# A change to a kernel

A Trainium2 kernel in raw Bass. Each change is traced through the code before it is run; then its result is given, and at the end why.

## The inputs

From the reference program:

~~~python
kernel_name = 'mk_adaln_d1_jaxref_r4_dd7f69'
_drawn_inputs = setup_inputs
def setup_inputs(seed: int=0):
    np.random.seed(seed)
    _w = jnp.asarray
    def _L0_attn_setup():
        import jax, jax.numpy as jnp
        import numpy as np
        BH = 32
        BW = 32
        key = jax.random.key(seed)
        k1, k2, k3, k4 = jax.random.split(key, 4)
        B, S, K, N = (2, 512, 1024, 1024)
        data = jax.random.normal(k1, (B, S, K), dtype=jnp.float32)
        weight = jax.random.normal(k2, (N, K), dtype=jnp.float32) * 0.02
        bias = jax.random.normal(k3, (N,), dtype=jnp.float32) * 0.02
        Nb, Kb = (N // BH, K // BW)
        block_on = jax.random.uniform(k4, (Nb, Kb)) < 0.3
        mask = jnp.repeat(jnp.repeat(block_on, BH, axis=0), BW, axis=1).astype(jnp.int32)
        return {'data': data, 'mask': mask, 'weight': weight, 'bias': bias}
    _L0_attn_in = _L0_attn_setup()
    def _L0_ffn_setup():
        import jax, jax.numpy as jnp
        import numpy as np
        D_MODEL = 1024
        D_FF = 2752
        def _dequant_matmul(x, w_int, s):
            w = w_int.astype(jnp.float32) * s
            return x @ w.T
        key = jax.random.key(seed)
        ks = jax.random.split(key, 7)
        x = jax.random.normal(ks[0], (4, 512, D_MODEL), dtype=jnp.float32)
        gate_w = jax.random.randint(ks[1], (D_FF, D_MODEL), -128, 128, dtype=jnp.int32)
        up_w = jax.random.randint(ks[2], (D_FF, D_MODEL), -128, 128, dtype=jnp.int32)
        down_w = jax.random.randint(ks[3], (D_MODEL, D_FF), -128, 128, dtype=jnp.int32)
        gate_s = jax.random.uniform(ks[4], (D_FF, 1), dtype=jnp.float32) * 0.01
        up_s = jax.random.uniform(ks[5], (D_FF, 1), dtype=jnp.float32) * 0.01
        down_s = jax.random.uniform(ks[6], (D_MODEL, 1), dtype=jnp.float32) * 0.01
        return {'x': x, 'gate_w': gate_w, 'gate_s': gate_s, 'up_w': up_w, 'up_s': up_s, 'down_w': down_w, 'down_s': down_s}
    _L0_ffn_in = _L0_ffn_setup()
    _L0_c = _w((lambda *s: np.random.randn(*s).astype(np.float32) * 0.05)(1, 1024))
    _L0_wmod = _w((lambda *s: np.random.randn(*s).astype(np.float32) * 0.05)(1024, 6 * 1024) * 1024 ** (-0.5))
    _d = {'L0_attn_data': _L0_attn_in['data'], 'L0_attn_mask': _L0_attn_in['mask'], 'L0_attn_weight': _L0_attn_in['weight'], 'L0_attn_bias': _L0_attn_in['bias'], 'L0_ffn_gate_w': _L0_ffn_in['gate_w'], 'L0_ffn_gate_s': _L0_ffn_in['gate_s'], 'L0_ffn_up_w': _L0_ffn_in['up_w'], 'L0_ffn_up_s': _L0_ffn_in['up_s'], 'L0_ffn_down_w': _L0_ffn_in['down_w'], 'L0_ffn_down_s': _L0_ffn_in['down_s'], 'L0_c': _L0_c, 'L0_wmod': _L0_wmod}
    _x0 = _d['L0_attn_data']
    _d['L0_attn_data'] = jax.random.normal(jax.random.fold_in(jax.random.key(seed), 1), (1, 2048, 1024), dtype=_x0.dtype)
    del _x0
    return _d
def setup_inputs(seed=0):
    import zlib
    import numpy as np
    out = dict(_drawn_inputs(seed))
    spreads = {}
    factors = {'L0_attn_bias': 7.937}
    for name, (base, spread) in spreads.items():
        noise = np.random.default_rng([zlib.crc32(name.encode()), seed]).standard_normal(out[name].shape)
        drawn = base * np.exp(spread * noise) if base else spread * noise
        out[name] = jnp.asarray(drawn.astype(out[name].dtype))
    for name, factor in factors.items():
        out[name] = (out[name] * factor).astype(out[name].dtype)
    return out
~~~

## The kernel

This version passes the check below. Parts that the changes do not touch are left out, as marked.

~~~python
from contextlib import ExitStack
import concourse.bass as bass
from concourse import mybir
F32 = mybir.dt.float32
F16 = mybir.dt.float16
I32 = mybir.dt.int32
ALU = mybir.AluOpType
ACT = mybir.ActivationFunctionType
AXX = mybir.AxisListType.X
P = 128
EPS = 1e-5
GATE_FLOOR = 0.25
def adaln_kernel(nc, data, mask, weight, bias, gate_w, gate_s, up_w, up_s, down_w, down_s, c_in, wmod, out):
    T, D = data.shape[1], data.shape[2]
    F = gate_w.shape[0]
    Q = 32
    A = P // Q
    KT = D // P
    KA = D // A
    NT = T // P
    H = 512
    FT = F // P
    FL = F - FT * P
    FA = FT * Q
    NF = FT + 1
    assert FL == P // 2 and NF % 2 == 0 and D == 2 * H and KA == KT * Q
    BT = H // P
    NB = T // H
    NQ = 4
    QB = D // Q // NQ
    FC = 3
    CF = FT // FC
    LO = 2048.0
    W_MAX = 128.0
    x_v = data.rearrange("o (n p) d -> (o n) p d", p=P)
    out_v = out.rearrange("o (n p) d -> (o n) p d", p=P)
    x1_d = nc.dram_tensor("x1_scratch", (NT, P, D), F32).ap()
    h_d = nc.dram_tensor("h_scratch", (NT, P, 2 * D), F16).ap()
    h_blk = h_d.rearrange("(b t) p e -> b p t e", t=BT)
    w_v = weight.rearrange("(q b j) (a k) -> q a j b k", q=NQ, j=Q, a=A)
    m_v = mask.rearrange("(q b j) (a k) -> q a j b k", q=NQ, j=Q, a=A)
# ... lines 42 to 46 left out
    with ExitStack() as ctx:
        ctx.enter_context(nc.allow_non_contiguous_dma(reason="the scales of the weights, once, 22 KB"))
        def sem(name):
            return ctx.enter_context(nc.semaphore(name))
        wgu = ctx.enter_context(nc.sbuf_tensor("wgu", [P, FT * 2 * D + D], F16))
        wgu_u = wgu[:, :].rearrange("p (u e) -> p u e", e=D)
        gbs = ctx.enter_context(nc.sbuf_tensor("gbs", [P, D], F32))
        small = ctx.enter_context(nc.sbuf_tensor("small", [P, 304], F32))
        WORK = nc.sbuf_bytes_remaining // 64 * 64
        work = ctx.enter_context(nc.sbuf_tensor("work", [P, WORK // 4], F32))
        top = [0, 0]
        def carve(phase, nbytes, dt=F32):
            o = top[phase]
            top[phase] = o + nbytes
            assert top[phase] <= WORK, (phase, top[phase], WORK)
            v = work[:, o // 4:(o + nbytes) // 4]
            return v if dt == F32 else v.bitcast(dt)
# ... lines 64 to 74 left out
        NS = 3
# ... lines 76 to 85 left out
        DC = A * CF * Q
# ... lines 87 to 89 left out
        wst = [pre[:, 2048 * k:2048 * (k + 1)] for k in range(2)]
        mst = [pre[:, 4096 + 2048 * k:4096 + 2048 * (k + 1)].bitcast(I32) for k in range(2)]
        NM = 3
        PIECE = KT * H
        mp = [pre[:, 8192 + PIECE * k:8192 + PIECE * (k + 1)] for k in range(NM)]
# ... lines 95 to 102 left out
        def cols(n):
            used[0] += n
            assert used[0] <= 304
            return small[:, used[0] - n:used[0]]
        cvec = cols(KT)
        csil = cols(KT)
        colm = cols(4 * KT)
        sgs = cols(NF)
        sus = cols(NF)
        msum = [cols(QB * KT) for _ in range(2)]
        bnst = [cols(12) for _ in range(2)]
        mv = [cols(2) for _ in range(2)]
        ve = [cols(1) for _ in range(2)]
        rstd = [cols(1) for _ in range(2)]
        mhalf = cols(1)
        eps = cols(1)
        one = cols(1)
        two = cols(1)
        bmx = cols(4)
        bma = cols(4)
        sc = cols(10)
        spare = cols(5)
        pA = ctx.enter_context(nc.psum_tensor("pA", [P, 4, H], F32))
        pB = ctx.enter_context(nc.psum_tensor("pB", [P, 4, H], F32))
        z1T, z2T = pB[:, 0:2, :], pB[:, 2:4, :]
        colp = pB[:, 2, 0:2 * KT]
        colp2 = pA[:, 3, 0:2 * KT]
        sump = pB[:, 3, 0:QB * KT]
        rowp = [pB[:, 2:4, :].rearrange("p h n -> p (h n)"),
                pB[:, 0:2, :].rearrange("p h n -> p (h n)")]
        consts_set = sem("consts_set")
        c_loaded = sem("c_loaded")
        silu_c_done = sem("silu_c_done")
        scales_loaded = sem("scales_loaded")
        bias_loaded = sem("bias_loaded")
        ds_loaded = sem("ds_loaded")
        piece_loaded = [sem(f"piece_loaded{k}") for k in range(NM)]
        dve_summed = sem("dve_summed")
        pool_summed = sem("pool_summed")
        piece_scaled = sem("piece_scaled")
        acc_used = sem("acc_used")
        cols2_copied = sem("cols2_copied")
        wm_loaded = [sem(f"wm_loaded{k}") for k in range(2)]
        mask_summed = sem("mask_summed")
        mask_total = sem("mask_total")
        mask_bits = sem("mask_bits")
        w_masked = sem("w_masked")
        w_turned = sem("w_turned")
        cols1_ready = sem("cols1_ready")
        cols2_ready = sem("cols2_ready")
        ga_ready = sem("ga_ready")
        gb_ready = sem("gb_ready")
        bounds_in = sem("bounds_in")
        bounds_out = sem("bounds_out")
        dve_step = sem("dve_step")
# ... lines 158 to 168 left out
        pair_free = sem("pair_free")
# ... lines 170 to 182 left out
        gu_done = sem("gu_done")
        silu_done = sem("silu_done")
        h2_done = sem("h2_done")
        h2hi_done = sem("h2hi_done")
        down_done = sem("down_done")
        down_read = sem("down_read")
        tmp_ready = sem("tmp_ready")
        scaled = sem("scaled")
        res_ready = sem("res_ready")
        x1_loaded = [sem(f"x1_loaded{k}") for k in range(4)]
        res_stored = [sem(f"res_stored{k}") for k in range(4)]
        PIECE_COUNT = [16 * (m // NM + 1) for m in range(12)]
        DVE_SUMMED = {0: 2, 1: 4, 2: 6, 3: 8, 4: 9, 5: 10, 6: 12, 8: 14, 10: 15}
        POOL_SUMMED = {7: 2, 9: 4, 11: 5}
        UNIT_INC = 16 * A
        ND = FC * (D // P) + 1
        primed = (h2_done, res_ready, dn_turned, dn_cast, down_read)
        PRIMED = 1
        NCONST = 12
        block = ctx.enter_context(nc.Block())
        class Tile:
            def __init__(self, j, o):
                self.j, self.o = j, o
                self.n, self.half, self.par = 2 * j + o, j + o // 2, o % 2
            def __add__(self, d):
                return Tile(self.j, self.o + d)
        LAST = NT - 1
        FIRST_LOOPED, PAIRS = 5, (NT - 8) // 2
        def static(t, lo, hi):
            return not isinstance(t.n, int) or lo <= t.n <= hi
        def each_tile(eng, step, first=0):
            for i in range(first, FIRST_LOOPED):
                step(Tile(0, i))
            with eng.Fori(0, PAIRS) as j:
                step(Tile(j, FIRST_LOOPED))
                step(Tile(j, FIRST_LOOPED + 1))
            for i in range(FIRST_LOOPED + 2 * PAIRS, NT + 1):
                step(Tile(0, i))
        def units(t):
            if static(t, 2, LAST):
                for s in range(NS):
                    r = NS * (t.o - 2) + s
                    yield s, 2 * NS * t.j + r, NS * t.j + r // 2, r % 2
            if not static(t, 0, LAST - 1) and static(t, 0, LAST):
                yield 0, NS * (NT - 2), FT, 0
        NU = 2 * FT + 1
        assert NS * (NT - 2) == 2 * FT
        def trailing(t):
            return {0: [], 1: [], 2: [], 3: [Tile(0, 0), Tile(0, 1)]}.get(t.n if isinstance(t.n, int) else None, [t + (-2)])
        def halves_of(v, h, src):
            if v in (2, 5):
                return [(acc[v][:, h * H:(h + 1) * H], src)]
            by_tile = acc[v].rearrange("p (c a i) -> p a c i", c=KT, a=A)
            return [(by_tile[:, 2 * h + k], src[:, k * KA:(k + 1) * KA].rearrange("p (c i) -> p c i", c=KT))
                    for k in range(A // 2)]
        def wait_summed(eng, m):
            if m in DVE_SUMMED:
                eng.wait_ge(dve_summed, DVE_SUMMED[m])
            else:
                eng.wait_ge(pool_summed, POOL_SUMMED[m])
        @block.sync
        def _(sp):
            def load_x(t):
                sp.dma_start(xt[t.par], x_v[t.n]).then_inc(x_loaded[t.par], 16)
            def load_piece(m):
                if m >= NM:
                    wait_summed(sp, m - NM)
                dst = mp[m % NM].rearrange("p (t n) -> p t n", t=KT)
                sp.dma_start(dst, mod_v[:, :, m * H:(m + 1) * H]).then_inc(piece_loaded[m % NM], 16)
            def load_units(t):
                for s, u, c, g in units(t):
                    if static(t, 3, NT):
                        sp.wait_ge(unit_turned, u - NS + 1)
                    dst = stg[s].rearrange("p (b k) -> p b k", b=A)
                    for a in range(A):
                        rows = slice(Q * a, Q * (a + 1))
                        if isinstance(c, int) and c == FT:
                            for gg in range(2):
                                sp.dma_start(dst[rows, 2 * gg:2 * gg + 2], gu_l[gg][a]).then_inc(unit_loaded[s], 16)
                        else:
                            sp.dma_start(dst[rows], gu_v[g][c, a]).then_inc(unit_loaded[s], 16)
            def load_quarter(q):
                if q >= 2:
                    sp.wait_ge(w_turned, q - 1)
                for a in range(A):
                    rows = slice(Q * a, Q * (a + 1))
                    sp.dma_start(mst[q % 2].rearrange("p (b k) -> p b k", b=QB)[rows], m_v[q, a])\
                      .then_inc(wm_loaded[q % 2], 16)
                    sp.dma_start(wst[q % 2].rearrange("p (b k) -> p b k", b=QB)[rows], w_v[q, a])\
                      .then_inc(wm_loaded[q % 2], 16)
            load_x(Tile(0, 0))
            load_piece(0)
            load_piece(1)
            load_x(Tile(0, 1))
            load_piece(2)
            load_piece(3)
            for q in range(NQ):
                load_quarter(q)
            load_piece(4)
            load_piece(5)
            for i in range(2):
                sp.wait_ge(x_copied, i + 1)
                sp.wait_ge(z_done[0], i + 1)
                load_x(Tile(0, i + 2))
            for m in range(6, 10):
                load_piece(m)
            def step(t):
                if static(t, 1, LAST - 3):
                    sp.wait_ge(z_done[0], t.n + 2)
                    sp.wait_ge(xg_ready, t.n + 2)
                    load_x(t + 3)
                if static(t, 1, LAST - 1):
                    load_units(t + 1)
                if isinstance(t.n, int) and t.n == 1:
                    load_piece(10)
                    load_piece(11)
            each_tile(sp, step, 1)
            sp.wait_ge(t_done[0], NT)
            sp.dma_start(ds, down_s.rearrange("n o -> o n").to_broadcast([P, D])).then_inc(ds_loaded, 16)
            def load_h(b):
                sp.dma_start(hT_in, h_blk[b].rearrange("p t e -> p t e")).then_inc(ht_loaded, 16)
# ... lines 304 to 309 left out
            def load_dn(v, dq, fq):
                sp.wait_ge(dn_turned, v + PRIMED)
                for a in range(A):
                    dst = dstg[Q * a:Q * (a + 1), 0:DC].rearrange("p (b k) -> p b k", b=A)
                    sp.dma_start(dst, dn_v[dq, fq, a]).then_inc(dn_loaded, 16)
# ... lines 315 to 322 left out
            G = 2 * BT
            def load_x1(b, g):
                if not isinstance(b, int) or b or g >= 4:
                    sp.wait_ge(res_stored[g % 4], 32 * b + 16 * (g // 4))
                sp.dma_start(io[g % 4], x1_d[BT * b + g // 2, :, (g % 2) * H:(g % 2 + 1) * H])\
                  .then_inc(x1_loaded[g % 4], 16)
            def store_block(b, last):
                for k in range(2):
                    sp.wait_ge(x1_stored[k], 16 * NT // 2)
# ... lines 332 to 351 left out
        def _(pool):
# ... lines 353 to 369 left out
            def link(*ins):
                for i in ins:
                    i.then_inc(pool_step, 1)
                steps[0] += len(ins)
                pool.wait_ge(pool_step, steps[0])
            def rstd_of(L, n):
                pool.wait_ge(mv_done[L], n + 1)
                pool.tensor_tensor(ve[L], mv[L][:, 1:2], eps, ALU.add).then_inc(ve_done[L], 1)
                pool.wait_ge(ve_done[L], n + 1)
                pool.tensor_tensor(rstd[L], ve[L], mhalf, ALU.pow).then_inc(rstd_done[L], 1)
            def add_bias(t):
                pool.wait_ge(x_loaded[t.par], 16 * t.half + 16)
                pool.tensor_tensor(xg[t.par], xt[t.par], gab, ALU.add).then_inc(xg_ready, 1)
            rstd_of(0, 0)
            pool.tensor_copy(xg[0], xt[0]).then_inc(x_copied, 1)
            rstd_of(0, 1)
            pool.tensor_copy(xg[1], xt[1]).then_inc(x_copied, 1)
            for q in range(NQ):
                pool.wait_ge(mask_bits, q + 1)
                w = wst[q % 2].rearrange("p (b i) -> p b i", i=Q)
                bits = msum[q % 2].rearrange("p (b o) -> p b o", o=1).to_broadcast([P, QB * KT, Q])
                pool.tensor_tensor(w, w, bits, ALU.mult).then_inc(w_masked, 1)
            def sum_right(v):
                pool.wait_ge(piece_scaled, v - 2)
                if v < 5:
                    pool.wait_ge(acc_used, v - 1)
                w = mp[(2 * v + 1) % NM].rearrange("p (t n) -> p t n", t=KT)
                n = KT // 2
                while n > 1:
                    link(pool.tensor_tensor(w[:, 0:n], w[:, 0:n], w[:, n:2 * n], ALU.add))
                    n //= 2
                for (dst, a), (_, b) in zip(halves_of(v, 1, w[:, 0]), halves_of(v, 1, w[:, 1])):
                    pool.tensor_tensor(dst, a, b, ALU.add).then_inc(pool_summed, 1)
            def lo_part(r):
                pool.wait_ge(hi_ready, r.n + 1)
                pool.tensor_tensor(hs[r.par][:, 1, :], hf, hs[r.par][:, 0, :], ALU.subtract).then_inc(lo_ready, 1)
                pool.wait_ge(lo_ready, r.n + 1)
                pool.dma_start(h_d[r.n], hs[r.par].rearrange("p s e -> p (s e)")).then_inc(h_stored[r.par], 16)
            def step(t):
                tile = t.n if isinstance(t.n, int) else None
                if tile == 3:
                    pool.wait_ge(bounds_in, 4)
                    pool.partition_all_reduce(bma, bmx, P, bass.bass_isa.ReduceOp.max).then_inc(bounds_out, 1)
                if static(t, 0, LAST - 2):
                    rstd_of(0, t.n + 2)
                if tile == 0:
                    pool.wait_ge(ga_ready, 1)
                    pool.wait_ge(x_copied, 2)
                    for i in range(2):
                        pool.tensor_tensor(xg[i], xg[i], gab, ALU.add).then_inc(xg_ready, 1)
                for r in trailing(t):
                    lo_part(r)
                if static(t, 0, LAST):
                    rstd_of(1, t.n)
                    pool.wait_ge(x1_ready, t.n + 1)
                if static(t, 0, LAST - 2):
                    add_bias(t + 2)
                if static(t, 0, LAST):
                    pool.dma_start(x1_d[t.n], x1[t.par]).then_inc(x1_stored[t.par], 16)
                if tile in (0, 1, 3):
                    sum_right({0: 3, 1: 4, 3: 5}[tile])
            each_tile(pool, step)
            lo_part(Tile(0, LAST))
            def finish(q, k, loaded):
                pool.wait_ge(down_read, q + 1 + PRIMED)
                pool.tensor_tensor(tmp, tmp, gbs[:, (k % 2) * H:(k % 2 + 1) * H], ALU.mult).then_inc(scaled, 1)
                pool.wait_ge(scaled, q + 1)
                pool.wait_ge(x1_loaded[k], loaded)
                pool.tensor_tensor(io[k], tmp, io[k], ALU.add).then_inc(res_ready, 1)
            pool.wait_ge(gb_ready, 1)
            with pool.Fori(0, 2 * NB) as r:
                for k in range(4):
                    finish(4 * r + k, k, 16 * r + 16)
        @block.scalar
        def _(act):
            act.wait_ge(consts_set, NCONST)
            act.dma_start(cvec, c_in.rearrange("o (p t) -> (o p) t", p=P)).then_inc(c_loaded, 16)
            act.wait_ge(c_loaded, 16)
            act.activation(csil, cvec, ACT.Silu).then_inc(silu_c_done, 1)
            wait_summed(act, 0)
            act.dma_start(gab, bias.rearrange("(o n) -> o n", o=1).to_broadcast([P, D])).then_inc(bias_loaded, 16)
            for s_in, s_col, r in ((gate_s, sgs, 0), (up_s, sus, P // 2)):
                for a in range(A):
                    src = s_in[FA * a:FA * (a + 1), :].rearrange("(c i) o -> i (c o)", i=Q)
                    act.dma_start(s_col[Q * a:Q * (a + 1), 0:FT], src).then_inc(scales_loaded, 16)
                act.dma_start(s_col[r:r + FL, FT:NF], s_in[FT * P:F, :]).then_inc(scales_loaded, 16)
            act.wait_ge(acc_used, 2)
            act.activation(colm[:, 0:KT], colp[:, 0:KT], ACT.Copy).then_inc(cols1_ready, 1)
            act.activation(colm[:, KT:2 * KT], colp[:, KT:2 * KT], ACT.Copy, bias=1.0).then_inc(cols1_ready, 1)
            act.wait_ge(cols1_ready, 2)
            def shift_scale(dst, src, L):
                for c in range(KT):
                    last = act.activation(dst[:, c, :], src[:, c, :], ACT.Identity,
                                          scale=colm[:, (2 * L + 1) * KT + c:(2 * L + 1) * KT + c + 1],
                                          bias=colm[:, 2 * L * KT + c:2 * L * KT + c + 1])
                return last
            z1T_c = z1T.rearrange("p h (c t) -> p (h c) t", t=P)
            z2T_c = z2T.rearrange("p h (c t) -> p (h c) t", t=P)
            hf_c = hf.rearrange("p (c t) -> p c t", c=KT)
            def turn_out(t):
                act.wait_ge(t_done[0], t.n + 1)
                if static(t, 2, NT):
                    act.wait_ge(attn_done, t.n - 1)
                shift_scale(hT1[t.par], z1T_c, 0).then_inc(hT1_ready, 1)
            turn_out(Tile(0, 0))
            def second_input(r):
                act.wait_ge(t_done[1], r.n + 1)
                if static(r, 1, NT):
                    act.wait_ge(lo_ready, r.n)
                shift_scale(hf_c, z2T_c, 1).then_inc(hf_ready, 1)
                act.wait_ge(hf_ready, r.n + 1)
                if static(r, 2, NT):
                    act.wait_ge(h_stored[r.par], 16 * r.half)
                act.activation(hs[r.par][:, 0, :], hf, ACT.Copy).then_inc(hi_ready, 1)
            def scale_right(v):
                m = 2 * v + 1
                act.wait_ge(piece_loaded[m % NM], PIECE_COUNT[m])
                w = mp[m % NM].rearrange("p (t n) -> p t n", t=KT)
                for t in range(KT):
                    last = act.activation(w[:, t], w[:, t], ACT.Copy, scale=csil[:, t:t + 1])
                last.then_inc(piece_scaled, 1)
            def step(t):
                tile = t.n if isinstance(t.n, int) else None
                if static(t, 0, LAST - 1):
                    turn_out(t + 1)
                if tile in (1, 2):
                    scale_right(tile + 2)
                if tile == 2:
                    act.wait_ge(w_turned, NQ)
                if tile == 3:
                    act.wait_ge(cols2_ready, 2)
                    second_input(Tile(0, 0))
                for s, u, c, g in units(t):
                    act.wait_ge(unit_turned, u + 1)
                    act.activation(wgu_u[:, 2 * c + g, :], trn[s], ACT.Copy).then_inc(unit_cast, 1)
                for r in trailing(t):
                    if tile != 3 or r.n:
                        second_input(r)
                if tile == 3:
                    scale_right(5)
                if tile == FIRST_LOOPED - 1:
                    wait_summed(act, 10)
                    wait_summed(act, 11)
            each_tile(act, step)
            def tile_out(n, c, k):
                act.wait_ge(gu_done, n + 1)
                act.wait_ge(h2_done, n + PRIMED)
                act.activation(silu, pA[:, 2 * k, :], ACT.Silu, scale=sgs[:, bass.ds(c, 1)]).then_inc(silu_done, 1)
                act.wait_ge(h2_done, n + 1 + PRIMED)
                act.activation(h2[:, 0, c, :], pA[:, 2 * k + 1, :], ACT.Copy, scale=1.0 / LO).then_inc(h2hi_done, 1)
            def last_tile_out(n):
                k, lo_h, up_h = 2 * ((NF - 1) % 2), slice(0, FL), slice(FL, P)
                act.wait_ge(gu_done, n + 1)
                act.wait_ge(h2_done, n + PRIMED)
                act.activation(silu[up_h], pA[lo_h, k, :], ACT.Silu, scale=sgs[lo_h, FT:NF]).then_inc(silu_done, 1)
                act.wait_ge(h2_done, n + 1 + PRIMED)
                act.activation(h2[lo_h, 0, FT, :], pA[up_h, k, :], ACT.Copy, scale=1.0 / LO)
                act.activation(h2[up_h, 0, FT, :], pA[up_h, k, :], ACT.Copy, scale=1.0 / LO).then_inc(h2hi_done, 1)
            def dn_out(v, dq, fq):
                act.wait_ge(dn_turned, v + 1 + PRIMED)
                dst = wd[:, CF * fq:CF * (fq + 1), bass.ds(P * dq, P)]
                act.activation(dst, dtrn[:, 0:DC].rearrange("p (c d) -> p c d", c=CF), ACT.Copy).then_inc(dn_cast, 1)
            def last_dn_out():
                act.wait_ge(dn_turned, ND + PRIMED)
                act.activation(wd[0:FL, FT, :], dtrn[0:FL, :], ACT.Copy)
                act.activation(wd[FL:P, FT, :], dtrn[FL:P, :], ACT.Copy, scale=1.0 / LO).then_inc(dn_cast, 1)
            def out_half(q, k):
                act.wait_ge(down_done, q + 1)
                act.wait_ge(res_ready, q + PRIMED)
                act.activation(tmp, pB[:, 2 * k, :], ACT.Copy).then_inc(tmp_ready, 1)
            def down_out(b):
                with act.Fori(0, BT) as ts:
                    for k in range(2):
                        out_half(2 * BT * b + 2 * ts + k, k)
# ... lines 544 to 569 left out
        def _(pe):
            def transpose(L, t):
                z, dst, taken = ((z1, z1T, hT1_ready), (z2, z2T, hf_ready))[L]
                zc = z.rearrange("p (c k) -> p c k", c=KT)
                pe.wait_ge(z_done[L], t.n + 1)
                if static(t, 1, NT):
                    pe.wait_ge(taken, t.n)
                for c in range(KT):
                    last = pe.transpose(dst[:, c // 4, (c % 4) * P:(c % 4 + 1) * P], zc[:, c], ident)
                last.then_inc(t_done[L], 1)
            def attend(t, h):
                if h == 0:
                    pe.wait_ge(hT1_ready, t.n + 1)
                    if static(t, 2, NT):
                        pe.wait_ge(pair_free, t.n - 1)
                for c in range(KT):
                    last = pe.matmul(pA[:, 2 * t.par + h, :], hT1[t.par][:, c, :], wT[:, c, h * H:(h + 1) * H],
                                     start=(c == 0), stop=(c == KT - 1))
                if h == 1:
                    last.then_inc(attn_done, 1)
            def columns(v, dst):
                for h in range(2):
                    wait_summed(pe, 2 * v + h)
                for c in range(KT):
                    last = pe.matmul(dst[:, c:c + 1], acc[v][:, P * c:P * (c + 1)], one, start=True, stop=True)
                last.then_inc(acc_used, 1)
            def gate_row(v, dst):
                for h in range(2):
                    wait_summed(pe, 2 * v + h)
                for h in range(2):
                    last = pe.matmul(dst[:, h * H:(h + 1) * H], two.to_broadcast([P, P]), acc[v][:, h * H:(h + 1) * H],
                                     start=True, stop=True)
                last.then_inc(acc_used, 1)
            def mask_total_of(q):
                pe.wait_ge(mask_summed, q + 1)
                pe.matmul(sump, blk1, msum[q % 2], start=True, stop=True).then_inc(mask_total, 1)
            pe.wait_ge(consts_set, NCONST)
            transpose(0, Tile(0, 0))
            for v in range(2):
                columns(v, colp[:, KT * v:KT * (v + 1)])
            mask_total_of(0)
            transpose(0, Tile(0, 1))
            mask_total_of(1)
            mask_total_of(2)
            pe.wait_ge(w_turned, NQ // 2)
            attend(Tile(0, 0), 0)
            mask_total_of(3)
            attend(Tile(0, 1), 0)
            pe.wait_ge(w_turned, NQ)
            attend(Tile(0, 0), 1)
            gate_row(2, rowp[0])
            transpose(0, Tile(0, 2))
            attend(Tile(0, 1), 1)
            def step(t):
                tile = t.n if isinstance(t.n, int) else None
                if static(t, 0, LAST):
                    attend(t, 0)
                if tile == 3:
                    for v in (3, 4):
                        columns(v, colp2[:, KT * (v - 3):KT * (v - 2)])
                if static(t, 0, LAST - 1):
                    transpose(0, t + 1)
                if tile == LAST:
                    gate_row(5, rowp[1])
                if tile != 3:
                    transpose(1, t + (-2))
                if tile == 3:
                    pe.wait_ge(cols2_copied, 1)
                if static(t, 0, LAST):
                    attend(t, 1)
                if tile == 3:
                    transpose(1, Tile(0, 1))
            each_tile(pe, step, 2)
            def gate_up(b, n, c, k):
                pe.wait_ge(ht_loaded, 16 * b + 16)
                pe.wait_ge(pair_free, NT + n - 1)
                for g in range(2):
                    for kc in range(KT):
                        for s in range(2):
                            last = pe.matmul(pA[:, 2 * k + g, :], wgu_u[:, 2 * c + g, P * kc:P * (kc + 1)], hT[:, s, kc],
                                             start=(kc == 0 and s == 0), stop=(kc == KT - 1 and s == 1))
                last.then_inc(gu_done, 1)
            def last_gate_up(n):
                pe.wait_ge(pair_free, NT + n - 1)
                for kc in range(KT):
                    for s in range(2):
                        last = pe.matmul(pA[:, 2 * ((NF - 1) % 2), :], wgu_u[:, 2 * FT, P * kc:P * (kc + 1)], hT[:, s, kc],
                                         start=(kc == 0 and s == 0), stop=(kc == KT - 1 and s == 1))
                last.then_inc(gu_done, 1)
            def down(b, ts, k):
                q = 2 * BT * b + 2 * ts + k
                pe.wait_ge(pair_free, NT + NF * b + FT)
                for c in range(FT):
                    for s in range(2):
                        pe.matmul(pB[:, 2 * k + s, :], h2[:, s, c, bass.ds(P * ts, P)], wd[:, c, k * H:(k + 1) * H],
                                  start=(c == 0), stop=(c == FT - 1 and s == 1))
                pe.wait_ge(pair_free, NT + NF * b + NF)
                pe.matmul(pB[:, 2 * k, :], h2[:, 0, FT, bass.ds(P * ts, P)], wd[:, FT, k * H:(k + 1) * H],
                          start=False, stop=True).then_inc(down_done, 1)
                pe.wait_ge(down_read, q + PRIMED)
# ... lines 670 to 690 left out
        def _(dve):
            steps = [0]
            def link(*ins):
                for i in ins:
                    i.then_inc(dve_step, 1)
                steps[0] += len(ins)
                dve.wait_ge(dve_step, steps[0])
            def stats(L, n, src):
                for h in range(2):
                    dve.bn_stats(bnst[L][:, 6 * h:6 * h + 6], src[:, h * H:(h + 1) * H])
                dve.drain()
                dve.bn_aggr(mv[L], bnst[L]).then_inc(mv_done[L], 1)
            def normalise(L, t):
                z, src = ((z1, xt[t.par]), (z2, x1[t.par]))[L]
                dve.wait_ge(rstd_done[L], t.n + 1)
                if static(t, 1, NT):
                    dve.wait_ge(t_done[L], t.n)
                dve.tensor_scalar(z.rearrange("p (c a i) -> p a c i", c=KT, a=A),
                                  src.rearrange("p (a c i) -> p a c i", c=KT, a=A),
                                  mv[L][:, 0:1], rstd[L], ALU.subtract, ALU.mult).then_inc(z_done[L], 1)
            def norm1(t):
                dve.wait_ge(x_loaded[t.par], 16 * t.half + 16)
                stats(0, t.n, xt[t.par])
                normalise(0, t)
            def residual(t):
                dve.wait_ge(attn_done, t.n + 1)
                if static(t, 2, NT):
                    dve.wait_ge(x1_stored[t.par], 16 * t.half)
                ps = pA[:, 2 * t.par:2 * t.par + 2, :].rearrange("p h n -> p (h n)")
                dve.tensor_tensor(x1[t.par], ps, ga, ALU.mult).then_inc(pair_free, 1)
                dve.wait_ge(pair_free, t.n + 1)
                dve.wait_ge(xg_ready, t.n + 1)
                dve.tensor_tensor(x1[t.par], x1[t.par], xg[t.par], ALU.add).then_inc(x1_ready, 1)
                dve.wait_ge(x1_ready, t.n + 1)
                stats(1, t.n, x1[t.par])
            def turn_units(t):
                for s, u, c, g in units(t):
                    dve.wait_ge(unit_loaded[s], UNIT_INC * (t.n - 1) if not (isinstance(c, int) and c == FT)
                                else UNIT_INC * (NT - 2) + 2 * UNIT_INC)
                    if static(t, 3, NT):
                        dve.wait_ge(unit_cast, u - NS + 1)
                    dve.transpose(trn[s].rearrange("p (c b i) -> p c b i", c=KT, b=A),
                                  stg[s].rearrange("p (b c i) -> p c b i", b=A, c=KT)).then_inc(unit_turned, 1)
            def clamp_gate(dst, tmp_row, src):
                link(dve.tensor_scalar(tmp_row, src, 0.0, -0.5, ALU.is_ge, ALU.add))
                link(dve.tensor_scalar(dst.bitcast(I32), src.bitcast(I32), 0x7FFFFFFF, None, ALU.bitwise_and))
                link(dve.scalar_tensor_tensor(out=dst, in0=dst, scalar=2 * GATE_FLOOR, in1=tmp_row,
                                              op0=ALU.max, op1=ALU.mult))
            def sum_half(v, h):
                m = 2 * v + h
                dve.wait_ge(piece_loaded[m % NM], PIECE_COUNT[m])
                if v in (2, 3, 4):
                    dve.wait_ge(acc_used, v - 1)
                w = mp[m % NM].rearrange("p (t n) -> p t n", t=KT)
                link(*[dve.tensor_scalar(dst, src, csil[:, 0:1], None, ALU.mult) for dst, src in halves_of(v, h, w[:, 0])])
                for t in range(1, KT):
                    sums = [dve.scalar_tensor_tensor(out=dst, in0=src, scalar=csil[:, t:t + 1], in1=dst,
                                                     op0=ALU.mult, op1=ALU.add) for dst, src in halves_of(v, h, w[:, t])]
                    if t < KT - 1:
                        link(*sums)
                for i in sums:
                    i.then_inc(dve_summed, 1)
            def mask_sums(q):
                dve.wait_ge(wm_loaded[q % 2], 2 * A * 16 * (q // 2 + 1))
                dve.tensor_reduce(msum[q % 2], mst[q % 2].rearrange("p (b i) -> p b i", i=Q), AXX, ALU.add)\
                   .then_inc(mask_summed, 1)
            dve.wait_ge(consts_set, NCONST)
            norm1(Tile(0, 0))
            norm1(Tile(0, 1))
            dve.wait_ge(silu_c_done, 1)
            for m in range(4):
                sum_half(m // 2, m % 2)
            mask_sums(0)
            for q in range(NQ):
                dve.wait_ge(mask_total, q + 1)
                dve.tensor_scalar(msum[q % 2], sump, 0.0, None, ALU.is_gt).then_inc(mask_bits, 1)
                if q + 1 < NQ:
                    mask_sums(q + 1)
                dve.wait_ge(w_masked, q + 1)
                dve.transpose(wT[:, :, QB * Q * q:QB * Q * (q + 1)].rearrange("p c (b i) -> p c b i", i=Q),
                              wst[q % 2].rearrange("p (b c i) -> p c b i", b=QB, c=KT)).then_inc(w_turned, 1)
            for h in range(2):
                sum_half(2, h)
            def gate_a():
                dve.wait_ge(acc_used, 3)
                clamp_gate(ga, x1[1], rowp[0])
                dve.wait_ge(bias_loaded, 16)
                dve.tensor_tensor(gab, gab, ga, ALU.mult).then_inc(ga_ready, 1)
                dve.wait_ge(ga_ready, 1)
            def scales():
# ... lines 781 to 783 left out
                link(dve.tensor_copy(s_b, colp2[:, 0:KT]))
                dve.tensor_scalar(one_cb, colp2[:, KT:2 * KT], 1.0, None, ALU.add).then_inc(cols2_copied, 1)
                dve.wait_ge(cols2_copied, 1)
                for k, v in enumerate((one_cb, s_b, sgs, sus)):
# ... lines 788 to 793 left out
                def power(bound, p, s, inv):
                    link(dve.tensor_scalar(bound, bound, 2.0 ** -60, 2.0 ** 60, ALU.max, ALU.min))
                    link(dve.tensor_scalar(p.bitcast(I32), bound.bitcast(I32), 0x7F800000, None, ALU.bitwise_and))
                    link(dve.tensor_scalar(s.bitcast(I32), p.bitcast(I32), -1.0, float((2 * 127 + 14) << 23),
                                           ALU.mult, ALU.add))
                    link(dve.tensor_scalar(inv, p, 2.0 ** -14, None, ALU.mult))
# ... lines 800 to 807 left out
                link(dve.tensor_scalar(sus, sus, i1, s2, ALU.mult, ALU.mult))
                dve.tensor_scalar(one_cb, one_cb, s1, None, ALU.mult).then_inc(cols2_ready, 1)
                dve.tensor_scalar(s_b, s_b, s1, None, ALU.mult).then_inc(cols2_ready, 1)
            def gate_b():
                dve.wait_ge(acc_used, 6)
                clamp_gate(gbs[:, :], sgn, rowp[1])
                dve.wait_ge(ds_loaded, 16)
                dve.scalar_tensor_tensor(out=gbs[:, :], in0=gbs[:, :], scalar=sc[:, 9:10], in1=ds,
                                         op0=ALU.mult, op1=ALU.mult).then_inc(gb_ready, 1)
            def step(t):
                tile = t.n if isinstance(t.n, int) else None
                late_units = tile in (2, 3)
                if tile == 3:
                    scales()
                if not late_units:
                    turn_units(t)
                if static(t, 0, LAST - 2):
                    norm1(t + 2)
                if tile == 0:
                    gate_a()
                if static(t, 1, NT):
                    normalise(1, t + (-1))
                if static(t, 0, LAST):
                    residual(t)
                if late_units:
                    turn_units(t)
                if tile in (0, 1, 3):
                    sum_half({0: 3, 1: 4, 3: 5}[tile], 0)
            each_tile(dve, step)
            gate_b()
            def tile_out(n, c, k):
                dve.wait_ge(silu_done, n + 1)
                up = pA[:, 2 * k + 1, :]
                dve.scalar_tensor_tensor(out=up, in0=up, scalar=sus[:, bass.ds(c, 1)], in1=silu, op0=ALU.mult, op1=ALU.mult)\
                   .then_inc(h2_done, 1)
                dve.wait_ge(h2_done, n + 1 + PRIMED)
                dve.wait_ge(h2hi_done, n + 1)
                dve.scalar_tensor_tensor(out=h2[:, 1, c, :], in0=h2[:, 0, c, :], scalar=-LO, in1=up,
                                         op0=ALU.mult, op1=ALU.add).then_inc(pair_free, 1)
            def last_tile_out(n):
                up_h = slice(FL, P)
                dve.wait_ge(silu_done, n + 1)
                up = pA[up_h, 2 * ((NF - 1) % 2), :]
                dve.scalar_tensor_tensor(out=up, in0=up, scalar=sus[up_h, FT:NF], in1=silu[up_h], op0=ALU.mult,
                                         op1=ALU.mult).then_inc(h2_done, 1)
                dve.wait_ge(h2_done, n + 1 + PRIMED)
                dve.wait_ge(h2hi_done, n + 1)
                dve.scalar_tensor_tensor(out=h2[up_h, 0, FT, :], in0=h2[up_h, 0, FT, :], scalar=-LO, in1=up,
                                         op0=ALU.mult, op1=ALU.add).then_inc(pair_free, 1)
            def turn_dn(v):
                dve.wait_ge(dn_loaded, A * 16 * (v + 1))
                dve.wait_ge(dn_cast, v + PRIMED)
                dve.transpose(dtrn[:, 0:DC].rearrange("p (c b i) -> p c b i", c=CF, b=A),
                              dstg[:, 0:DC].rearrange("p (b c i) -> p c b i", b=A, c=CF)).then_inc(dn_turned, 1)
            def down_out(b):
                with dve.Fori(0, BT) as ts:
                    for k in range(2):
                        dve.wait_ge(tmp_ready, 2 * BT * b + 2 * ts + k + 1)
                        dve.scalar_tensor_tensor(out=tmp, in0=pB[:, 2 * k + 1, :], scalar=1.0 / LO, in1=tmp,
                                                 op0=ALU.mult, op1=ALU.add).then_inc(down_read, 1)
            tile_out(0, 0, 0)
            tile_out(1, 1, 1)
# ... lines 870 to 889 left out
_INS = ['L0_attn_data', 'L0_attn_mask', 'L0_attn_weight', 'L0_attn_bias', 'L0_ffn_gate_w', 'L0_ffn_gate_s',
        'L0_ffn_up_w', 'L0_ffn_up_s', 'L0_ffn_down_w', 'L0_ffn_down_s', 'L0_c', 'L0_wmod']
def kernel(**inputs):
# ... lines 893 to 897 left out
    for name in _INS:
        a = np.ascontiguousarray(inputs[name])
        arrays[f"in_{name}"] = a
        args.append(nc.dram_tensor(f"in_{name}", a.shape, mybir.dt.from_np(a.dtype), kind="ExternalInput").ap())
    shape = np.asarray(inputs['L0_attn_data']).shape
    out = nc.dram_tensor("out_0", shape, F32, kind="ExternalOutput").ap()
# ... lines 904 to 907 left out
~~~

## The check

Each version is built for the chip and then run in the instruction-level simulator with its race detector on. The run must end, and the outputs must be finite and agree with the reference within bounds. A version can fail by a data race, a semaphore race, a deadlock, NaN or inf, wrong values, a read of memory that it has not written, or a refusal by the build. The simulator fills memory that was never written with NaN and refuses most reads of bytes that still belong to an earlier tile.

## Change 1, to the kernel above

~~~diff
--- before.py
+++ after.py
@@ -126,7 +126,7 @@
         pB = ctx.enter_context(nc.psum_tensor("pB", [P, 4, H], F32))
         z1T, z2T = pB[:, 0:2, :], pB[:, 2:4, :]
         colp = pB[:, 2, 0:2 * KT]
-        colp2 = pA[:, 3, 0:2 * KT]
+        colp2 = pA[:, 1, 0:2 * KT]
         sump = pB[:, 3, 0:QB * KT]
         rowp = [pB[:, 2:4, :].rearrange("p h n -> p (h n)"),
                 pB[:, 0:2, :].rearrange("p h n -> p (h n)")]
@@ -142,7 +142,8 @@
         piece_scaled = sem("piece_scaled")
         acc_used = sem("acc_used")
         cols2_copied = sem("cols2_copied")
-        wm_loaded = [sem(f"wm_loaded{k}") for k in range(2)]
+        m_loaded = [sem(f"m_loaded{k}") for k in range(2)]
+        w_loaded = [sem(f"w_loaded{k}") for k in range(2)]
         mask_summed = sem("mask_summed")
         mask_total = sem("mask_total")
         mask_bits = sem("mask_bits")
@@ -192,8 +193,8 @@
         x1_loaded = [sem(f"x1_loaded{k}") for k in range(4)]
         res_stored = [sem(f"res_stored{k}") for k in range(4)]
         PIECE_COUNT = [16 * (m // NM + 1) for m in range(12)]
-        DVE_SUMMED = {0: 2, 1: 4, 2: 6, 3: 8, 4: 9, 5: 10, 6: 12, 8: 14, 10: 15}
-        POOL_SUMMED = {7: 2, 9: 4, 11: 5}
+        DVE_SUMMED = {0: 2, 2: 4, 3: 6, 4: 7, 5: 8, 6: 10, 8: 12, 10: 13}
+        POOL_SUMMED = {1: 2, 7: 4, 9: 6, 11: 7}
         UNIT_INC = 16 * A
         ND = FC * (D // P) + 1
         primed = (h2_done, res_ready, dn_turned, dn_cast, down_read)
@@ -228,7 +229,7 @@
         NU = 2 * FT + 1
         assert NS * (NT - 2) == 2 * FT
         def trailing(t):
-            return {0: [], 1: [], 2: [], 3: [Tile(0, 0), Tile(0, 1)]}.get(t.n if isinstance(t.n, int) else None, [t + (-2)])
+            return {0: [], 1: [], 2: [], 3: [Tile(0, 0)], 4: [Tile(0, 1), Tile(0, 2)]}.get(t.n if isinstance(t.n, int) else None, [t + (-2)])
         def halves_of(v, h, src):
             if v in (2, 5):
                 return [(acc[v][:, h * H:(h + 1) * H], src)]
@@ -263,13 +264,17 @@
                             sp.dma_start(dst[rows], gu_v[g][c, a]).then_inc(unit_loaded[s], 16)
             def load_quarter(q):
                 if q >= 2:
+                    sp.wait_ge(mask_summed, q - 1)
+                for a in range(A):
+                    rows = slice(Q * a, Q * (a + 1))
+                    sp.dma_start(mst[q % 2].rearrange("p (b k) -> p b k", b=QB)[rows], m_v[q, a])\
+                      .then_inc(m_loaded[q % 2], 16)
+                if q >= 2:
                     sp.wait_ge(w_turned, q - 1)
                 for a in range(A):
                     rows = slice(Q * a, Q * (a + 1))
-                    sp.dma_start(mst[q % 2].rearrange("p (b k) -> p b k", b=QB)[rows], m_v[q, a])\
-                      .then_inc(wm_loaded[q % 2], 16)
                     sp.dma_start(wst[q % 2].rearrange("p (b k) -> p b k", b=QB)[rows], w_v[q, a])\
-                      .then_inc(wm_loaded[q % 2], 16)
+                      .then_inc(w_loaded[q % 2], 16)
             load_x(Tile(0, 0))
             load_piece(0)
             load_piece(1)
@@ -384,14 +389,9 @@
             pool.tensor_copy(xg[0], xt[0]).then_inc(x_copied, 1)
             rstd_of(0, 1)
             pool.tensor_copy(xg[1], xt[1]).then_inc(x_copied, 1)
-            for q in range(NQ):
-                pool.wait_ge(mask_bits, q + 1)
-                w = wst[q % 2].rearrange("p (b i) -> p b i", i=Q)
-                bits = msum[q % 2].rearrange("p (b o) -> p b o", o=1).to_broadcast([P, QB * KT, Q])
-                pool.tensor_tensor(w, w, bits, ALU.mult).then_inc(w_masked, 1)
             def sum_right(v):
-                pool.wait_ge(piece_scaled, v - 2)
-                if v < 5:
+                pool.wait_ge(piece_scaled, {0: 1, 3: 2, 4: 3, 5: 4}[v])
+                if v in (3, 4):
                     pool.wait_ge(acc_used, v - 1)
                 w = mp[(2 * v + 1) % NM].rearrange("p (t n) -> p t n", t=KT)
                 n = KT // 2
@@ -400,6 +400,13 @@
                     n //= 2
                 for (dst, a), (_, b) in zip(halves_of(v, 1, w[:, 0]), halves_of(v, 1, w[:, 1])):
                     pool.tensor_tensor(dst, a, b, ALU.add).then_inc(pool_summed, 1)
+            sum_right(0)
+            for q in range(NQ):
+                pool.wait_ge(mask_bits, q + 1)
+                pool.wait_ge(w_loaded[q % 2], A * 16 * (q // 2 + 1))
+                w = wst[q % 2].rearrange("p (b i) -> p b i", i=Q)
+                bits = msum[q % 2].rearrange("p (b o) -> p b o", o=1).to_broadcast([P, QB * KT, Q])
+                pool.tensor_tensor(w, w, bits, ALU.mult).then_inc(w_masked, 1)
             def lo_part(r):
                 pool.wait_ge(hi_ready, r.n + 1)
                 pool.tensor_tensor(hs[r.par][:, 1, :], hf, hs[r.par][:, 0, :], ALU.subtract).then_inc(lo_ready, 1)
@@ -446,6 +453,14 @@
             act.dma_start(cvec, c_in.rearrange("o (p t) -> (o p) t", p=P)).then_inc(c_loaded, 16)
             act.wait_ge(c_loaded, 16)
             act.activation(csil, cvec, ACT.Silu).then_inc(silu_c_done, 1)
+            def scale_right(v):
+                m = 2 * v + 1
+                act.wait_ge(piece_loaded[m % NM], PIECE_COUNT[m])
+                w = mp[m % NM].rearrange("p (t n) -> p t n", t=KT)
+                for t in range(KT):
+                    last = act.activation(w[:, t], w[:, t], ACT.Copy, scale=csil[:, t:t + 1])
+                last.then_inc(piece_scaled, 1)
+            scale_right(0)
             wait_summed(act, 0)
             act.dma_start(gab, bias.rearrange("(o n) -> o n", o=1).to_broadcast([P, D])).then_inc(bias_loaded, 16)
             for s_in, s_col, r in ((gate_s, sgs, 0), (up_s, sus, P // 2)):
@@ -481,13 +496,6 @@
                 if static(r, 2, NT):
                     act.wait_ge(h_stored[r.par], 16 * r.half)
                 act.activation(hs[r.par][:, 0, :], hf, ACT.Copy).then_inc(hi_ready, 1)
-            def scale_right(v):
-                m = 2 * v + 1
-                act.wait_ge(piece_loaded[m % NM], PIECE_COUNT[m])
-                w = mp[m % NM].rearrange("p (t n) -> p t n", t=KT)
-                for t in range(KT):
-                    last = act.activation(w[:, t], w[:, t], ACT.Copy, scale=csil[:, t:t + 1])
-                last.then_inc(piece_scaled, 1)
             def step(t):
                 tile = t.n if isinstance(t.n, int) else None
                 if static(t, 0, LAST - 1):
@@ -496,15 +504,13 @@
                     scale_right(tile + 2)
                 if tile == 2:
                     act.wait_ge(w_turned, NQ)
-                if tile == 3:
-                    act.wait_ge(cols2_ready, 2)
-                    second_input(Tile(0, 0))
                 for s, u, c, g in units(t):
                     act.wait_ge(unit_turned, u + 1)
                     act.activation(wgu_u[:, 2 * c + g, :], trn[s], ACT.Copy).then_inc(unit_cast, 1)
+                if tile == 3:
+                    act.wait_ge(cols2_ready, 2)
                 for r in trailing(t):
-                    if tile != 3 or r.n:
-                        second_input(r)
+                    second_input(r)
                 if tile == 3:
                     scale_right(5)
                 if tile == FIRST_LOOPED - 1:
@@ -624,21 +630,24 @@
                 tile = t.n if isinstance(t.n, int) else None
                 if static(t, 0, LAST):
                     attend(t, 0)
-                if tile == 3:
-                    for v in (3, 4):
-                        columns(v, colp2[:, KT * (v - 3):KT * (v - 2)])
                 if static(t, 0, LAST - 1):
                     transpose(0, t + 1)
                 if tile == LAST:
                     gate_row(5, rowp[1])
-                if tile != 3:
+                if tile == 4:
+                    transpose(1, Tile(0, 1))
+                elif tile != 3:
                     transpose(1, t + (-2))
-                if tile == 3:
+                if tile == 4:
                     pe.wait_ge(cols2_copied, 1)
                 if static(t, 0, LAST):
                     attend(t, 1)
                 if tile == 3:
-                    transpose(1, Tile(0, 1))
+                    pe.wait_ge(pair_free, 3)
+                    for v in (3, 4):
+                        columns(v, colp2[:, KT * (v - 3):KT * (v - 2)])
+                if tile == 4:
+                    transpose(1, Tile(0, 2))
             each_tile(pe, step, 2)
             def gate_up(b, n, c, k):
                 pe.wait_ge(ht_loaded, 16 * b + 16)
@@ -751,15 +760,16 @@
                 for i in sums:
                     i.then_inc(dve_summed, 1)
             def mask_sums(q):
-                dve.wait_ge(wm_loaded[q % 2], 2 * A * 16 * (q // 2 + 1))
+                dve.wait_ge(m_loaded[q % 2], A * 16 * (q // 2 + 1))
                 dve.tensor_reduce(msum[q % 2], mst[q % 2].rearrange("p (b i) -> p b i", i=Q), AXX, ALU.add)\
                    .then_inc(mask_summed, 1)
             dve.wait_ge(consts_set, NCONST)
             norm1(Tile(0, 0))
+            dve.wait_ge(silu_c_done, 1)
+            sum_half(0, 0)
             norm1(Tile(0, 1))
-            dve.wait_ge(silu_c_done, 1)
-            for m in range(4):
-                sum_half(m // 2, m % 2)
+            for h in range(2):
+                sum_half(1, h)
             mask_sums(0)
             for q in range(NQ):
                 dve.wait_ge(mask_total, q + 1)
~~~

### Trace

1. The hunks in order.
- `colp2` moves from pA bank 3 to pA bank 1.
- `wm_loaded` is split into `m_loaded` and `w_loaded`.
- `DVE_SUMMED` and `POOL_SUMMED` are renumbered, and piece 1 goes to Pool.
- `trailing` gives tile 3 only [0] and tile 4 [1, 2].
- `load_quarter` loads `mst` behind `mask_summed` and `wst` behind `w_turned`.
- Pool gains `sum_right(0)`, a new table of `piece_scaled` counts and a `w_loaded` wait in the masking loop.
- ACT gains `scale_right(0)` directly after `csil`. In tile 3, `second_input` moves behind the units.
- PE moves `columns(3)` and `columns(4)` to the end of tile 3, behind `pair_free` 3. `transpose(1, 1)` and `transpose(1, 2)` move to tile 4.
- DVE `mask_sums` waits on `m_loaded`. DVE drops `sum_half(0, 1)` and runs `sum_half(0, 0)` before `norm1` of tile 1.

2. Do the tables match the increments? On DVE, piece 0 gives 2, piece 2 gives 4, 3 gives 6, 4 gives 7, 5 gives 8, 6 gives 10, 8 gives 12 and 10 gives 13. On Pool, piece 1 gives 2, 7 gives 4, 9 gives 6 and 11 gives 7. Vectors 2 and 5 make one part per half and the others make two. Both tables agree. `piece_scaled` reaches 1, 2, 3, 4 for v = 0, 3, 4, 5, as the new table says.

3. Can slot reuse break? `load_piece(4)` refills `mp[1]` after `wait_summed(sp, 1)`, now `pool_summed` 2. That is the last read of piece 1, and Pool's adds follow `piece_scaled` 1. Closed.

4. Mask and weight loads. `mst[0]` is refilled for q = 2 after `mask_summed` 1, the increment of the reduce that read it. `m_loaded[0]` is then past its 64, because that reduce waited for it. `wst[0]` is refilled after `w_turned` 1, which follows `w_masked` 1 and Pool's `w_loaded[0]` >= 64. For q = 2 both waits are 128. `mask_sums(2)` overwrites `msum[0]` after DVE's wait for `w_masked` 1. No race remains there.

5. The new ACT instructions and their neighbours. `act.activation(csil, cvec, ACT.Silu).then_inc(silu_c_done, 1)` writes `csil`. The next ACT instructions are `act.wait_ge(piece_loaded[1], 16)` and `act.activation(w[:, t], w[:, t], ACT.Copy, scale=csil[:, t:t + 1])`, which reads `csil` as a pointer scale. Does anything order that read after the write? `piece_loaded[1]` rises from an SP DMA. SP reaches `load_piece(1)` after `load_x` and `load_piece(0)`, with no wait on ACT, so the count can arrive independently of the Silu.

6. Could the engine's own queue order it? The Trainium skill, on the VectorE page, says that program order does not make such a read safe. It reports a ScalarE accumulator output used as the next op's `scale` being read stale without a semaphore. This `csil` is a main output, but the same page treats a same-engine read after write as needing a semaphore. The kernel also waits on itself in like places: `act.wait_ge(cols1_ready, 2)` before `colm` serves as scale and bias, and `act.wait_ge(hf_ready, r.n + 1)` before `hf` is read.

7. How was it ordered before? `scale_right(3)` came after `wait_summed(act, 0)`. DVE's piece-0 sum follows `dve.wait_ge(silu_c_done, 1)`, so that wait carried the order back to ACT. In the new code `scale_right(0)` stands before `wait_summed(act, 0)`, and ACT itself never waits on `silu_c_done`. This is an unordered write and read of `csil`, at the very start of the kernel.

8. `colp2` in pA bank 1. The columns follow `pair_free` 3, so `residual(2)` has finished with banks 0 and 1. `attend(t, 0)` of tile 4 writes bank 0, and `attend(t, 1)` writes bank 1 only after `cols2_copied` 1. The copies read between those points. The first wait of `scales` lies in left-out lines and is not judged. The move itself is ordered.

9. Progress around tiles 3 and 4. DVE step 3 runs `scales`, `norm1(5)`, `normalise(1, 2)`, `residual(3)`, then `turn_units(3)`, because `late_units` holds for tile 3. `normalise(1, 2)` waits for `t_done[1]` >= 2. The second increment is `transpose(1, Tile(0, 1))`, now in PE step 4, and it waits for `hf_ready` >= 1.

10. Who raises `hf_ready` to 1? `second_input(Tile(0, 0))` in ACT step 3 does, now after the loop over `units(t)`. For tile 3, u = 3, 4, 5, and the first wait is `unit_turned` >= 4. DVE step 2 turned units 0 to 2, leaving the count at 3. The fourth increment is DVE's `turn_units(3)`, behind `normalise(1, 2)`.

11. That closes a cycle. DVE waits for PE's second `t_done[1]`, PE waits for ACT's first `hf_ready`, ACT waits for DVE's fourth `unit_turned`, and that turn is behind DVE's own wait. The earlier ACT code ran `second_input(Tile(0, 0))` before the units, which kept this open. In the new order the run cannot get past tile 3.

12. The start-up waits are acyclic. PE's `columns(0)` needs `pool_summed` 2, hence `piece_scaled` 1 and piece 1. Pool reaches `sum_right(0)` after `rstd_of(0, 1)`, which needs `norm1` of tile 1 on DVE. Of the piece sums, that norm follows only `sum_half(0, 0)`, whose piece is loaded. So execution gets past the `csil` read and reaches the cycle only much later.

13. Weighing. Two faults stand: the unordered `csil` read at start-up and the certain cycle at tile 3. The race comes first in execution, and its missing order does not depend on timing, so a detector following semaphore order should meet it before the engines stall. The forecast is a data race on `csil`. The deadlock is the alternative if same-queue accesses on ACT are counted as ordered.

Verdict before the run: it fails with a data race (chance of passing: 2 in 100).

### Result

The version failed with a data race.

~~~text
RaceCondition: Single-core race (core 0)
READ(small) without proper synchronization with prior op WRITE(small) which is Activation instruction #2, but this READ is only synchronized with Activation instructions through #0.
Prior Instruction I-968 : ACT Activation wait:S[c_loaded]>=16 out=[dt.float32@small_set+8:[[304, 128], [1, 8]]] in=[dt.float32@small_set:[[304, 128], [1, 8]], 0, 1, 0] func=ActivationFunctionType.Silu  update:S[silu_c_done]++1
Current Instruction I-970 : ACT Activation wait:S[piece_loaded1]>=16 out=[dt.float32@wgu_set+12288:[[22016, 128], [1, 512]]] in=[dt.float32@wgu_set+12288:[[22016, 128], [1, 512]], 0, dt.float32@small_set+8:[[304, 128], [1, 1]], 0] func=ActivationFunctionType.Copy 
~~~

## Trying a fix

Steps 5 to 7 found it: I-968 writes `csil` (`small_set+8`) as instruction #2, and I-970 reads it behind only `piece_loaded1` >= 16, synchronized through #0. ACT needs `silu_c_done` >= 1. Steps 9 to 11 name a second fault, so tile 3's `second_input` precedes the units again.

~~~diff
--- before.py
+++ after.py
@@ -461,4 +461,5 @@
                     last = act.activation(w[:, t], w[:, t], ACT.Copy, scale=csil[:, t:t + 1])
                 last.then_inc(piece_scaled, 1)
+            act.wait_ge(silu_c_done, 1)
             scale_right(0)
             wait_summed(act, 0)
@@ -505,11 +506,13 @@
                 if tile == 2:
                     act.wait_ge(w_turned, NQ)
+                if tile == 3:
+                    act.wait_ge(cols2_ready, 2)
+                    second_input(Tile(0, 0))
                 for s, u, c, g in units(t):
                     act.wait_ge(unit_turned, u + 1)
                     act.activation(wgu_u[:, 2 * c + g, :], trn[s], ACT.Copy).then_inc(unit_cast, 1)
-                if tile == 3:
-                    act.wait_ge(cols2_ready, 2)
                 for r in trailing(t):
-                    second_input(r)
+                    if tile != 3:
+                        second_input(r)
                 if tile == 3:
                     scale_right(5)
~~~

The new wait counts the Silu's only increment, so every later `csil` read on ACT is ordered. In tile 3, `hf_ready` 1 now needs only `cols2_ready` 2 and `t_done[1]` 1, both reached before DVE's `normalise(1, 2)`. Tile 4 turns its units first, so its two inputs close no cycle. The left-out buffer layout and the first waits of `scales` remain the risk, since sums and columns moved; a pass is likely. Chance of passing: 84 in 100.

The patched version passed the check.

The run confirms both edits together; the patched version was not run on a chip. `act.wait_ge(silu_c_done, 1)` cures the race. The second edit gives up the change's placing of tile 3's `second_input` behind the units; no run tested it alone. The forecast's "needs only `cols2_ready` 2 and `t_done[1]` 1" leaves out `turn_out(t + 1)`, which runs earlier in that ACT step with its own waits; it closes no cycle.

## Why change 1 failed

The deciding rule is that a same-engine read after write on ACT or DVE needs a wait that covers the write or an explicit drain; the message reports the read as without proper synchronization, and the Trainium skill's VectorE page says that AWS's compiler treats such a read as needing a semaphore. Before the change, `wait_summed(act, 0)` protected `scale_right(3)`, through DVE's own wait for the Silu.

On a chip the access is unsafe by that rule. The page's ScalarE measurement is of an accumulator output used as the next `scale`, though, and here the piece load may arrive late enough to hide the gap. Actual harm is not settled, and not run.

The trace in hindsight. Steps 5 to 7 decided it. One statement in step 1 is false: `transpose(1, 2)` does not move to tile 4. The earlier code already ran it there, through `transpose(1, t + (-2))`, and the change only puts it at the end of that step; `transpose(1, 1)` alone comes from tile 3. Nothing in steps 5 to 11 rests on it.

Steps 9 to 11 recount correctly, so the deadlock is a second fault in the printed code. The first run stopped before it, and no run shows it. The patched version lacks it: `second_input(Tile(0, 0))` again precedes the tile-3 units.

Step 8 left the first wait in `scales` open. The patched version's pass supports the `colp2` move in the simulator only.

To carry over. When a consumer is moved on its own engine closer to the producer of any operand that it reads, here a pointer scale, look for a semaphore path from that producer's completion to the read. A wait on an unrelated DMA load gives none, and the order may previously have come through another engine.
